# A change to a kernel

A Trainium2 kernel in raw Bass. Each change is traced through the code before it is run; then its result is given, and at the end why.

## The inputs

From the reference program:

~~~python
kernel_name = 'mk_gnn_resnorm_d4_gnn_r8_b416d5'
~~~

The reference program's inputs, by name, type and shape:

~~~text
x: float32 [6250, 48]
src: int32 [206250]
dst: int32 [206250]
edge_attr_40: float32 [206250, 40]
edge_weight: float32 [206250]
edge_weight1: float32 [206250, 1]
node_type_119: int32 [6250]
node_vec: float32 [6250]
L1_gnn_w_rel1: float32 [48, 48]
L1_gnn_w_root1: float32 [48, 48]
L1_gnn_b1: float32 [48]
L1_gnn_w_rel2: float32 [48, 48]
L1_gnn_w_root2: float32 [48, 48]
L1_gnn_b2: float32 [48]
L2_gnn_W1: float32 [48, 40]
L2_gnn_b1: float32 [48]
L2_gnn_W2: float32 [48, 48]
L2_gnn_b2: float32 [48]
L2_gnn_emb: float32 [119, 32]
L2_gnn_adaptW: float32 [32, 32]
L2_gnn_gamma: float32 [48]
L2_gnn_beta: float32 [48]
L3_gnn_W: float32 [48, 48]
L3_gnn_b: float32 [48]
~~~

## The kernel

This version passes the check below. Parts that the changes do not touch are left out, as marked.

~~~python
from contextlib import ExitStack
import concourse.bass as bass
from concourse import mybir
F32 = mybir.dt.float32
I32 = mybir.dt.int32
U32 = mybir.dt.uint32
BF16 = mybir.dt.bfloat16
F16 = mybir.dt.float16
ALU = mybir.AluOpType
ACT = mybir.ActivationFunctionType
AX = mybir.AxisListType
P = 128
H = 48
N = 6250
NT = -(-N // P)
NP = NT * P
HT = 13
LOOPS = 62
T = 2 * HT * LOOPS
EP = T * P
Q = 124
W = EP // Q
HE = HT * P
NEL = 119
G = 32
R = 40
CUTOFF = 6.0
EPS = 1e-5
BIG = 1e30
NTAB = 5
TROWS = NP + P
UW = H + 1 + G
DW = 10
DH = 64
# ... lines 35 to 39 left out
PADN = NP - 1
# ... lines 41 to 43 left out
PI = 3.141592653589793
def build(nc, x_n, dst_r, dst_c, src_c, src_f, e1_r, e1_c, ew_c, attr_t, z_f, nv_n,
          emb_t, emb, adapt_t, w_rel1, w_root1, b1, w_rel2, w_root2, b2,
          m_w1t, m_b1, m_w2t, m_b2, gamma, beta, w3, b3, out):
    xu_tab = nc.dram_tensor("xu_tab", [NP, UW], F32).ap()
    u_edges = nc.dram_tensor("u_edges", [2 * LOOPS, P, HT * G], F32).ap()
    adj = nc.dram_tensor("adj", [P, (NP + DH) * NT], BF16).ap()
    rel_f = nc.dram_tensor("rel_f", [Q, W], BF16).ap()
    sums = [nc.dram_tensor(f"sums{k}", [TROWS, H + 1], F32).ap() for k in range(NTAB)]
    max_tab = nc.dram_tensor("max_tab", [NP, 1], F32).ap()
    row_tab = nc.dram_tensor("row_tab", [NP, H], F32).ap()
    hmv_tab = nc.dram_tensor("hmv_tab", [NP, UW], F32).ap()
    hg_edges = nc.dram_tensor("hg_edges", [2 * LOOPS, P, HT * UW], F32).ap()
    with ExitStack() as ctx:
        def sb(name, shape, dt=F32):
            return ctx.enter_context(nc.sbuf_tensor(name, shape, dt))
        def sem(name):
# ... lines 61 to 67 stand in the diff
        cw_c = sb("cw_c", [P, T])
        src_i = sb("src_i", [P, T + 2 * HT], I32)
        hoff = sb("hoff", [1, Q], I32)
        coff = sb("coff", [1, Q], I32)
# ... lines 72 to 75 left out
        nv = sb("nv", [P, NT])
        iota_f = sb("iota_f", [P, 2 * P])
        iota_p = sb("iota_p", [P, 2])
# ... lines 79 to 92 left out
        gam = sb("gam", [P, H])
        bet = sb("bet", [P, H])
# ... lines 95 to 97 left out
        ev = sb("ev", [NEL, 2 * G])
        embt = sb("embt", [G, NEL])
        adt = sb("adt", [G, G])
        half_pi = sb("half_pi", [P, 1])
# ... lines 102 to 114 left out
        rel_r = sb("rel_r", [Q, W], BF16)
        bad = sb("bad", [P, 8])
        bad_1 = sb("bad_1", [P, 1])
        flag = sb("flag", [1, 1], I32)
# ... lines 119 to 125 stand in the diff
            n = 1
            for s in shape:
                n *= s
            assert at[0] + n <= WORK, (at[0] + n, WORK)
            v = work[0:rows, at[0]:at[0] + n]
            at[0] += n
            if len(shape) == 2:
                v = v.rearrange("p (a b) -> p a b", b=shape[1])
            if len(shape) == 3:
                v = v.rearrange("p (a b c) -> p a b c", b=shape[1], c=shape[2])
            return v
# ... lines 137 to 139 left out
        g_rows = carve(a, P, UW)
# ... lines 141 to 150 left out
        g_oh = carve(a, P, NP)
        g_hmv = carve([at_oh], P, NT, UW)
        a = [at_oh]
        g_dst_b = carve(a, P, W)
        g_e1_b = carve(a, P, W)
        g_pen = carve(a, P, W)
        ps = ctx.enter_context(nc.psum_tensor("ps", [P, 8 * 512], F32))
        a = [0]
        dr_i = carve(a, Q, W)
        dr_f = carve(a, Q, W)
        e1_s = carve(a, Q, W)
        rst_f = carve(a, Q, W)
        rst_b = carve(a, Q, W)
        mx_f = carve(a, Q, W)
        mx_b = carve(a, Q, W)
        v_rest = work[:, 0:NT * G].rearrange("p (a b) -> p a b", b=G)
        base_i = carve(a, P, T)
        dc_i = carve(a, P, T)
# ... lines 169 to 175 stand in the diff
        idx_st = carve(a, P, 2, HT)
        G_ring = carve(a, P, 2, HT, UW)
        G_parts = G_ring.bitcast(BF16)
# ... lines 179 to 198 left out
        hwin = [carve(a, P, 3 * UW).bitcast(BF16) for _ in range(2)]
        eq = [carve(a, P, HT, P // 2).bitcast(BF16) for _ in range(2)]
        s1t = [carve(a, 2 * H + 1, PC) for _ in range(2)]
        hg = [carve(a, P, HT, UW) for _ in range(2)]
        gate = [carve(a, P, HT, H) for _ in range(2)]
        u_s = [carve(a, P, HT, G) for _ in range(2)]
        uv = carve(a, P, HT, G)
# ... lines 206 to 210 left out
        first = carve(a, P, HT)
# ... lines 212 to 214 left out
        parts = carve(a, P, NT, 3 * H // 2).bitcast(BF16)
        cat = carve(a, P, NT, 2 * H + 1)
        cat_t = carve([a[0]], P, NT, P)
# ... lines 218 to 223 stand in the diff
        agg = carve(l_at, P, NT, H + 1)
        ld = [carve(l_at, P, NT, H + 1) for _ in range(2)]
        tc = cat[:, :, 0:H]
# ... lines 227 to 231 left out
        gw_step = sem("gw_step")
        edge_ends = sem("edge_ends")
# ... lines 234 to 239 stand in the diff
        rel_rows_made = sem("rel_rows_made")
        rel_stored = sem("rel_stored")
        zeros_made = sem("zeros_made")
        tabs_zeroed = sem("tabs_zeroed")
        ohz_made = sem("ohz_made")
        ev_mm = sem("ev_mm")
        ev_made = sem("ev_made")
        uv_mm = sem("uv_mm")
# ... lines 248 to 252 left out
        shifted = sem("shifted")
# ... lines 254 to 256 left out
        cos_arg = sem("cos_arg")
        cos_made = sem("cos_made")
# ... lines 259 to 261 left out
        win_taken = sem("win_taken")
        cleared = sem("cleared")
        carried = sem("carried")
        adj_stored = sem("adj_stored")
        store_turn = sem("store_turn")
        piece_done = sem("piece_done")
# ... lines 268 to 273 left out
        xu_made = sem("xu_made")
        xu_stored = sem("xu_stored")
# ... lines 276 to 291 left out
        dve_step = sem("dve_step")
# ... lines 293 to 348 left out
        def ps_run(bank, off, n, w):
            c = 512 * bank + off
            return ps[:, c:c + n * w].rearrange("p (a b) -> p a b", b=w)
# ... lines 352 to 355 left out
        pick_runs = [(0, 6, ps_run(5, 0, 6, UW)), (6, 6, ps_run(6, 0, 6, UW)), (12, 1, ps_run(2, 0, 1, UW))]
# ... lines 357 to 360 left out
        g_sums = ps[:, 0:NT * 64].rearrange("p (i c) -> p i c", c=64)
        part_sums = [ps[:, 1024 * h:1024 * (h + 1)].rearrange("p (w c) -> p w c", c=512) for h in range(2)]
        win_ps = [ps[:, 512 * (4 + j):512 * (4 + j) + WN] for j in range(4)]
        uv_ps = ps[:, 0:NT * 2 * G].rearrange("p (i c) -> p i c", c=2 * G)
        conv_ps = [ps[:, 512 * (3 + b):512 * (3 + b) + 10 * H].rearrange("p (a b) -> p a b", b=H) for b in range(5)]
        def read_flag(eng):
            eng.wait_ge(flag_made, 1)
            return eng.value_load(flag[0:1, 0:1], min_val=0, max_val=1)
        block = ctx.enter_context(nc.Block())
# ... lines 370 to 383 stand in the diff
                             (b1c[0:H, :], m_b1.unsqueeze(1)), (b1c[H:2 * H, :], m_b1.unsqueeze(1)),
# ... lines 385 to 392 stand in the diff
            sp.wait_ge(zeros_made, 1)
            for k in range(NTAB):
# ... lines 395 to 397 left out
            sp.wait_ge(xu_made, 1)
            sp.dma_start(xu_tab.rearrange("(i p) f -> p i f", p=P), xu).then_inc(xu_stored, 16)
            for k in range(TAIL):
                c = N * NT + k * 1024
                n = min(1024, (NP + DH) * NT - c)
                sp.dma_start(adj[:, c:c + n], zero[:, :].bitcast(BF16)[:, 0:n]).then_inc(adj_stored, 16)
            path = read_flag(sp)
            with sp.If(path < 1):
                sp.sem_inc(u_free[0], 1)
                sp.sem_inc(u_free[1], 1)
                with sp.Fori(0, LOOPS) as g:
                    for h in range(2):
                        sp.wait_ge(passes[0]["gathered"][h], (g + 1) * (16 * HT))
                        sp.dma_start(u_edges[bass.ds(g * 2 + h, 1)].rearrange("a p f -> (a p) f").rearrange("p (k f) -> p k f", f=G),
                                     G_ring[:, h, :, H + 1:UW]).then_inc(u_stored[h], 16)
# ... lines 413 to 415 left out
                        sp.wait_ge(piece_done, g * 2 + (h + 1))
# ... lines 417 to 419 left out
                        sp.dma_start(adj[:, bass.ds(c, DH * NT)], piece[h][:, 0:DH * NT]).then_inc(adj_stored, 16)
# ... lines 421 to 448 left out
            def general_rows(n, table, rows):
                sp.wait_ge(g_ready, n)
                sp.dma_start(table.rearrange("(i p) f -> p i f", p=P), rows).then_inc(g_tab, 16)
                sp.dma_start(g_dst_i.bitcast(I32), dst_c).then_inc(g_in, 16)
            with sp.If(path > 0):
                sp.wait_ge(g_ready, 1)
                sp.dma_start(g_dst_i.bitcast(I32), dst_c).then_inc(g_in, 16)
                sp.dma_start(g_e1, e1_c).then_inc(g_in, 16)
                with sp.Fori(0, Q) as q:
                    sp.wait_ge(g_seg_used, q + 1)
                    sp.sem_inc(store_turn, 1)
                    sp.dma_start(g_dst_b.bitcast(I32), dst_r[bass.ds(q, 1), :].to_broadcast([P, W])).then_inc(g_seg_in, 16)
                    sp.dma_start(g_e1_b, e1_r[bass.ds(q, 1), :].to_broadcast([P, W])).then_inc(g_seg_in, 16)
                sp.wait_ge(g_max_made, 1)
                with nc.allow_non_contiguous_dma(reason="one element per node, once"):
                    sp.dma_start(max_tab.rearrange("(i p) f -> p i f", p=P), g_max.unsqueeze(2)).then_inc(g_tab, 16)
# ... lines 465 to 471 left out
            def edge_loads(g, h):
# ... lines 473 to 476 left out
                sp.dma_start(attr_s[h][0:R, :], attr_t[:, bass.ds(n0, PC)]).then_inc(e_in[h], 16)
                sp.dma_start(attr_s[h][R:2 * R, :], attr_t[:, bass.ds(n0 + (HE - PC), PC)]).then_inc(e_in[h], 16)
                sp.dma_start(src_b[h].rearrange("p a b -> p (a b)").bitcast(I32),
                             src_f[bass.ds(n0, HE)].unsqueeze(0).to_broadcast([P, HE])).then_inc(e_in[h], 16)
                sp.dma_start(rel_b[h], rel_f.rearrange("q w -> (q w)")[bass.ds(n0, HE)].unsqueeze(0).to_broadcast([P, HE])).then_inc(e_in[h], 16)
            def u_loads(g, h):
# ... lines 483 to 485 left out
                sp.dma_start(u_s[h].rearrange("p a b -> p (a b)"),
                             u_edges[bass.ds(g * 2 + h, 1)].rearrange("a p f -> (a p) f")).then_inc(u_in[h], 16)
# ... lines 488 to 499 left out
            for k in range(NTAB):
                if k >= 2:
                    sp.wait_ge(sums_added, k - 1)
                sp.dma_start(ld[k % 2], sums[k][0:NP, :].rearrange("(i p) f -> p i f", p=P)).then_inc(sums_in[k % 2], 16)
# ... lines 504 to 510 left out
            sp.dma_start(out[0:full * P, :].rearrange("(i p) f -> p i f", p=P), X[:, 0:full, :]).then_inc(out_stored, 16)
            sp.dma_start(out[full * P:N, :], X[0:N - full * P, full, :]).then_inc(out_stored, 16)
            sp.wait_ge(out_stored, 32)
        @block.gpsimd
        def _(pool):
# ... lines 516 to 534 left out
            def general_gathers(m, table, width, tables):
                pool.wait_ge(g_tab, 16 * tables)
                with pool.Fori(0, T) as t:
                    pool.wait_ge(g_loops[m]["idx"], t + 1)
                    pool.sem_inc(pool_turn, 1)
                    pool.indirect_dma_start(g_rows[:, 0:width], None, table,
                                            bass.IndirectOffsetOnAxis(ap=g_idx_s.bitcast(U32), axis=0)).then_inc(g_loops[m]["row"], 16)
            def node_numbers(n):
                pool.wait_ge(g_ready, n)
                nc.gpsimd.iota(g_nodes.bitcast(I32), [[1, NP]], base=0, channel_multiplier=0).then_inc(g_iota, 1)
# ... lines 545 to 556 left out
            def scatter(g):
                for h in range(2):
                    pool.wait_ge(sidx_made[h], g + 1)
                    pool.wait_ge(smm_taken, g * 2 + h + 1)
                    for j in range(HT):
# ... lines 562 to 564 left out
                        pool.indirect_dma_start(sums[s % NTAB], bass.IndirectOffsetOnAxis(ap=sidx[h].bitcast(U32)[:, j:j + 1], axis=0),
# ... lines 566 to 573 left out
        def _(act):
# ... lines 575 to 577 left out
            def stage(k):
                pz = passes[k]
                def indices(g, h):
                    act.wait_ge(pz["used"][h], g + 1)
                    nc.scalar.copy(idx_st.bitcast(I32)[:, h, :], src_i[:, bass.ds(g * (2 * HT) + h * HT, HT)]).then_inc(pz["idx_ready"][h], 1)
                def columns(g, h):
                    wait(act, win_ready[h], g)
# ... lines 585 to 597 stand in the diff
                        if j == 8:
                            indices(g + h, 1 - h)
                            columns(g + 1, h)
                        c = act.value_load(toff[0:1, bass.ds(g * (2 * HT) + (h * HT + j), 1)], min_val=0, max_val=(DH - 1) * NT)
# ... lines 602 to 609 stand in the diff
                indices(0, 0)
                columns(0, 0)
                columns(0, 1)
# ... lines 613 to 618 stand in the diff
                    act.wait_ge(cat_turned, 13 * m + b + 1)
                    nc.scalar.copy(cat_t[0:K, 4 * b:4 * b + n, :].rearrange("p a b -> p (a b)"),
                                   ps[0:K, 512 * (b % 3):512 * (b % 3) + n * P]).then_inc(cat_taken, 1)
            act.wait_ge(rank_arg, 1)
# ... lines 623 to 630 stand in the diff
                stage(0)
            with act.If(path > 0):
                act.wait_ge(g_args, 1)
                nc.scalar.activation(ex_c[:, :], ex_c[:, :], ACT.Exp).then_inc(g_exps, 1)
# ... lines 635 to 640 stand in the diff
            act.wait_ge(s1_ones, 1)
            act.wait_ge(hmv_made, 1)
            def window(g, h):
                c = act.value_load(hcol[0:1, bass.ds(g * 2 + h, 1)], min_val=0, max_val=(NT - 1) * 3 * UW)
                nc.scalar.copy(hwin[h], HMV_flat[:, bass.ds(c, 6 * UW)]).then_inc(hwin_made[h], 1)
# ... lines 646 to 653 left out
            def third(g, general, first=False):
                for h in range(2):
                    wait(act, gate_mm[h], g)
                    for c in range(2):
                        act.wait_ge(z_mm, g * 4 + (2 * h + c + 1))
                        nc.scalar.activation(s1t[h][0:2 * H, c * CH:(c + 1) * CH], z_ps[c], ACT.Silu, bias=b1c[:, 0:1]).then_inc(silu_done, 1)
                    act.wait_ge(picked[h], g + 1)
                    wait(act, msg_made[h], g)
                    if general:
                        act.sem_inc(g_turn, 1)
                        nc.scalar.dma_start(hg[h].rearrange("p a b -> p (a b)"),
                                            hg_edges[bass.ds(g * 2 + h, 1)].rearrange("a p f -> (a p) f")).then_inc(g_hg_in, 16)
# ... lines 666 to 680 left out
                    elif not first:
                        take_sums(g - 1, 1)
            with act.If(path < 1):
                third(0, False, first=True)
                with act.Fori(1, LOOPS) as g:
                    third(g, False)
            with act.If(path > 0):
                third(0, True, first=True)
# ... lines 689 to 693 left out
            act.wait_ge(cat_made, 3)
            conv(2, H)
            sqrt_step(5)
# ... lines 697 to 703 stand in the diff
            for i in range(NT):
                ins = nc.tensor.matmul(uv_ps[:, i, :], ohz[:, i * P:(i + 1) * P], ev[:, :], start=True, stop=True)
            ins.then_inc(uv_mm, 1)
            pe.wait_ge(carry_out, 1)
            for c in range(4):
                ins = nc.tensor.transpose(ps[0:1, 7 * 512 + c * Q:7 * 512 + (c + 1) * Q], carry[:, c:c + 1], ident[0:Q, 0:Q])
            ins.then_inc(carry_rows, 1)
            pe.wait_ge(carry_scanned, 1)
            for c in range(2):
                ins = nc.tensor.transpose(ps[0:Q, 7 * 512 + 4 * Q + 4 * c:7 * 512 + 4 * Q + 4 * c + 1], cscan[0:1, c, :], ident[0:1, 0:1])
            nc.tensor.transpose(ps[0:1, 7 * 512:7 * 512 + P], bad_1[:, :], ident[:, :]).then_inc(carry_back, 1)
            pe.wait_ge(exp_made, 1)
            pe.wait_ge(uv_taken, 1)
            for b in range(HT):
                ins = nc.tensor.transpose(ps[:, b * P:b * P + Q], rst_b[:, b * P:(b + 1) * P], ident[0:Q, 0:Q])
            ins.then_inc(ex_turned, 1)
            def first_pass():
# ... lines 721 to 724 left out
                def window_products(g, h, j):
                    nc.tensor.matmul(win_ps[(h * HT + j) % 4], low_oh[h][:, j, :], win_oh[h][:, j, :], start=True, stop=False)
                    return pe.value_load(toff[0:1, bass.ds(g * (2 * HT) + (h * HT + j), 1)], min_val=0, max_val=(DH - 1) * NT)
                def windows(g, h, sums=None):
                    if sums:
                        pe.wait_ge(pz["oh_ready"][sums[1]], sums[0] + 1)
                        pe.wait_ge(pz["gathered"][sums[1]], (sums[0] + 1) * (16 * HT))
# ... lines 732 to 742 stand in the diff
                        if sums and 2 * j < HT:
                            tile_sums(sums[1], range(2 * j, min(2 * j + 2, HT)))
                def tile_sums(h, tiles):
# ... lines 746 to 778 left out
            def conv(m, source, K, rhs):
                pe.wait_ge(cat_made, m + 1)
                for b in range(13 + 1):
                    if b < 13:
                        if b >= 3:
                            pe.wait_ge(cat_taken, 13 * m + b - 2)
                        for i in range(4 * b, min(4 * b + 4, NT)):
                            c = 512 * (b % 3) + (i % 4) * P
                            ins = nc.tensor.transpose(ps[0:K, c:c + P], source[:, i, :], ident[:, :])
                        ins.then_inc(cat_turned, 1)
                    if b >= 1:
                        pe.wait_ge(cat_taken, 13 * m + b)
                        for i in range(4 * b - 4, min(4 * b, NT)):
                            ins = nc.tensor.matmul(conv_ps[i // 10][:, i % 10, :], cat_t[0:K, i, :], rhs, start=True, stop=True)
                ins.then_inc(conv_done, 1)
            path = read_flag(pe)
            def general_sums(m, rows, width):
                pe.wait_ge(g_ready, {G_FIRST: 2, 2: 3, 3: 4, 5: 6}[m])
                for b in range(7):
                    nc.tensor.matmul(ps[:, b * 512:(b + 1) * 512], zero[:, 0:P], zero[:, :], start=True, stop=False,
                                     skip_group_check=True)
                pe.sem_inc(g_loops[m]["mm"], 1)
                with pe.Fori(0, T) as t:
                    pe.wait_ge(g_loops[m]["row"], t * 16 + 16)
                    pe.wait_ge(g_loops[m]["oh"], t + 1)
                    for w in range(NT):
# ... lines 805 to 810 stand in the diff
            with pe.If(path > 0):
                general_sums(G_FIRST, g_wrows, AW)
# ... lines 813 to 819 left out
            def first_product(g, h):
# ... lines 821 to 826 left out
                pe.nop().then_inc(z_used[h], 1)
# ... lines 828 to 874 left out
        def _(dve):
            V = nc.vector
            n_step = [0]
            def step(ins):
                n_step[0] += 1
                ins.then_inc(dve_step, 1)
                dve.wait_ge(dve_step, n_step[0])
            def tt(o, x, y, op):
                step(V.tensor_tensor(o, x, y, op))
            def ts(o, x, s1, op0, s2=None, op1=None):
                step(V.tensor_scalar(o, x, s1, s2, op0, op1) if op1 is not None else V.tensor_scalar(o, x, s1, None, op0))
# ... lines 886 to 891 left out
            step(V.memset(HMV[:, NT, :, :], 0.0))
# ... lines 893 to 898 left out
            step(V.memset(half_pi[:, :], PI / 2))
            dve.wait_ge(consts_made, 2)
            step(V.tensor_copy(iota_f[:, :], iota_i[:, :]))
            step(V.tensor_copy(iota_p[:, :], ip_i[:, :]))
            ts(dump_i[:, :], iota_p[:, 0:1], float(NP), ALU.add)
            ts(ident[:, :], iota_f[:, 0:P], iota_p[:, 0:1], ALU.is_equal)
            step(V.tensor_copy(ident_b[:, :], ident[:, :]))
            step(V.tensor_copy(iota_b[:, :], iota_i[:, :]))
            ts(rank_w[:, 0:1], iota_p[:, 0:1], -LN3, ALU.mult, 63 * LN3, ALU.add)
            V.tensor_scalar(rank_w[:, 1:2], iota_p[:, 0:1], LN3, -63 * LN3, ALU.mult, ALU.add).then_inc(rank_arg, 1)
# ... lines 909 to 918 stand in the diff
            tt(toff[:, :].rearrange("p (q k) -> p q k", k=HT), biq[0:1, :, :], biq[0:1, :, 0].unsqueeze(2).to_broadcast([1, Q, HT]), ALU.subtract)
            ts(toff[:, :], toff[:, :], NT, ALU.mult)
            step(V.memset(coff[:, :], 0))
            tt(coff[:, 1:Q], hoff[:, 1:Q], hoff[:, 0:Q - 1], ALU.subtract)
            tt(win_c[:, 0:T], dc_i.bitcast(I32), bi, ALU.subtract)
            step(V.memset(src_i[:, T:T + 2 * HT], 0))
            step(V.memset(win_c[:, T:T + 2 * HT], 0.0))
            ts(low_c[:, 0:T].bitcast(I32), src_i[:, 0:T], 7, ALU.logical_shift_right)
            step(V.scalar_tensor_tensor(out=win_c[:, 0:T], in0=win_c[:, 0:T], scalar=float(NT), in1=low_c[:, 0:T].bitcast(I32), op0=ALU.mult, op1=ALU.add))
            ts(low_c.bitcast(I32), src_i[:, 0:T + 2 * HT], P - 1, ALU.bitwise_and)
            step(V.tensor_copy(low_c, low_c.bitcast(I32)))
            ts(base_c[:, :], bi.rearrange("p (q k) -> p q k", k=HT)[:, :, 0], -P, ALU.bitwise_and)
            tt(rel_c[:, :].rearrange("p (q k) -> p q k", k=HT), dc_i.bitcast(I32).rearrange("p (q k) -> p q k", k=HT),
               bc(base_c[:, :], HT), ALU.subtract)
# ... lines 933 to 938 stand in the diff
            step(V.tensor_copy(dr_f, dri))
            dve.wait_ge(edge_ends, 32)
# ... lines 941 to 945 left out
            tt(mx_f[:, 0:W - 1], mx_b[:, 0:W - 1], mx_b[:, 1:W], ALU.is_gt)
            step(V.tensor_reduce(bad[0:Q, 0:1], mx_f[:, 0:W - 1], AX.X, ALU.max))
            tt(bad[0:Q, 1:2], mx_b[:, W - 1:W], next_f[:, :], ALU.is_gt)
            tt(rst_f[:, 0:HT], tiles[:, :, P - 1], tiles[:, :, 0], ALU.subtract)
            step(V.tensor_reduce(bad[0:Q, 2:3], rst_f[:, 0:HT], AX.X, ALU.max))
            ts(bad[0:Q, 2:3], bad[0:Q, 2:3], float(DW - 1), ALU.is_gt)
            tt(rst_f[:, 0:HT - 1], tiles[:, 1:HT, 0], tiles[:, 0:HT - 1, 0], ALU.subtract)
            tt(rst_f[:, HT - 1:HT], next_f[:, :], tiles[:, HT - 1, 0].unsqueeze(1), ALU.subtract)
            step(V.tensor_reduce(bad[0:Q, 7:8], rst_f[:, 0:HT], AX.X, ALU.max))
            ts(bad[0:Q, 7:8], bad[0:Q, 7:8], float(DW - 1), ALU.is_gt)
            tt(bad[0:Q, 3:4], mx_b[:, W - 1:W], mx_b[:, 0:1], ALU.subtract)
            ts(bad[0:Q, 3:4], bad[0:Q, 3:4], float(DH - 1), ALU.is_gt)
            tt(bad[0:Q, 4:5], next_f[:, :], mx_b[:, 0:1], ALU.subtract)
            ts(bad[0:Q, 4:5], bad[0:Q, 4:5], float(DH), ALU.is_gt)
            ts(bad[0:1, 5:6], mx_b[0:1, 0:1], 0.0, ALU.is_gt)
# ... lines 961 to 970 stand in the diff
            d0, d1 = dr_f[:, 0:1], dr_f[:, W - 1:W]
            tt(pen[:, 0:1], prev_f[:, :], d0, ALU.not_equal)
            tt(pen[:, 1:2], next_f[:, :], d1, ALU.not_equal)
            tt(pen[:, 2:3], d0, d1, ALU.not_equal)
            ts(pen[:, :], pen[:, :], -BIG, ALU.mult)
            step(V.tensor_copy(carry[:, 0:1], mx_f[:, W - 1:W]))
# ... lines 977 to 980 left out
            step(V.tensor_copy(crow[:, :, :], ps[0:1, 7 * 512:7 * 512 + 4 * Q].rearrange("p (a b) -> p a b", b=Q)))
            step(V.memset(cscan[:, :, :], -BIG))
            step(V.tensor_tensor_scan(cst[:, 0, :], crow[:, 1, :], crow[:, 0, :], -BIG, ALU.add, ALU.max))
            step(V.tensor_tensor_scan(cst[:, 1, ::-1], crow[:, 3, ::-1], crow[:, 2, ::-1], -BIG, ALU.add, ALU.max))
# ... lines 985 to 987 left out
            step(V.tensor_reduce(bad_1[0:1, :], ps[0:1, 7 * 512:7 * 512 + P], AX.X, ALU.max))
            step(V.tensor_copy(flag[:, :], bad_1[0:1, :]))
            V.engine_nop().then_inc(flag_made, 1)
            for c in range(2):
                tt(cin[:, c:c + 1], ps[0:Q, 7 * 512 + 4 * Q + 4 * c:7 * 512 + 4 * Q + 4 * c + 1], pen[:, c:c + 1], ALU.add)
            tt(mx_f, mx_f, mx_b, ALU.max)
            for c, d in ((0, d0), (1, d1)):
# ... lines 995 to 1020 stand in the diff
                ns = 1 if k == 0 else 0
                n_fold = folds[0]
                folds[0] += 2 * LOOPS
                def fold(g, h):
                    n = (g * 2 + h + n_fold) * 3
                    dve.wait_ge(pz["used"][h], g + 2)
                    c = dve.value_load(acol[0:1, bass.ds(g * 2 + h, 1)], min_val=0, max_val=(NT - 1) * AW)
# ... lines 1028 to 1030 left out
                    else:
                        V.engine_nop().then_inc(fold_step, 1)
                    V.tensor_reduce(fold_s[h][:, :, 0:H + ns], v, AX.X, ALU.add).then_inc(fold_step, 1)
                    dve.wait_ge(fold_step, n + 2)
                    V.tensor_tensor(ACC_flat[:, bass.ds(c, 2 * AW)], ACC_flat[:, bass.ds(c, 2 * AW)],
# ... lines 1036 to 1043 left out
                def operands(g, h, first=False, last=False):
# ... lines 1045 to 1055 left out
                    if k == 0:
# ... lines 1057 to 1059 left out
                        V.tensor_tensor(gw[h], G_ring[:, h, :, 0:H + 1], bc(ex_c[:, bass.ds(t0, HT)], H + 1), ALU.mult).then_inc(gw_step, 1)
# ... lines 1061 to 1094 left out
            def take_products(k):
                def take(i, r):
# ... lines 1097 to 1099 left out
                    V.tensor_reduce(ACC_flat[:, bass.ds(i * AW, H)], v, AX.X, ALU.add).then_inc(block_summed, 1)
# ... lines 1101 to 1107 left out
            def layernorm(v, o, sq, gain=None, shift=None):
# ... lines 1109 to 1114 left out
                V.tensor_scalar(st[:, 1, :], st[:, 1, :], 1.0 / H, EPS, ALU.mult, ALU.add).then_inc(sqrt_in, 1)
# ... lines 1116 to 1127 left out
            def general_start(n, tables=True):
                V.engine_nop().then_inc(g_ready, 1)
# ... lines 1130 to 1135 left out
            def general_loop(m, index, body):
                lp = g_loops[m]
                with dve.Fori(0, T) as t:
# ... lines 1139 to 1142 left out
                    V.tensor_tensor(g_idx_s.bitcast(I32), index[:, bass.ds(t, 1)], g_zero, ALU.add).then_inc(lp["idx"], 1)
# ... lines 1144 to 1149 left out
            def first_body(t):
                one_hot_rows(t)
                dve.wait_ge(g_loops[G_FIRST]["row"], t * 16 + 16)
                V.tensor_tensor(g_wrows[:, 0:H + 1], g_rows[:, 0:H + 1], ex_c[:, bass.ds(t, 1)].to_broadcast([P, H + 1]),
                                ALU.mult).then_inc(g_loops[G_FIRST]["oh"], 1)
# ... lines 1155 to 1165 left out
            def general_first():
# ... lines 1167 to 1170 left out
                V.engine_nop().then_inc(g_seg_used, 1)
# ... lines 1172 to 1185 left out
                V.engine_nop().then_inc(g_max_made, 1)
                general_loop(G_MAX, g_dst, max_body)
                V.engine_nop().then_inc(g_args, 1)
# ... lines 1189 to 1196 left out
            with dve.If(path < 1):
                scatter_operands(0)
                V.engine_nop().then_inc(first_pass_over, 1)
# ... lines 1200 to 1202 left out
            ts(deg[:, :], ACC[:, 0:NT, H + 1], 1.0, ALU.add)
            ts(st[:, 4, :], ACC[:, 0:NT, H], 1e-30, ALU.max)
            step(V.reciprocal(st[:, 5, :], st[:, 4, :]))
            tt(ta, ACC[:, 0:NT, 0:H], bc(st[:, 5, :], H), ALU.mult)
            V.tensor_scalar(tb, ta, 0.0, None, ALU.min).then_inc(elu_in, 1)
            dve.wait_ge(elu_in, 1)
            ts(ta, ta, 0.0, ALU.max)
            dve.wait_ge(elu_out, 1)
            step(V.scalar_tensor_tensor(out=ta, in0=tb, scalar=-1.0, in1=ta, op0=ALU.add, op1=ALU.add))
            tt(ta, ta, X[:, :, :], ALU.add)
            layernorm(ta, X[:, :, :], tb)
            table_rows(X[:, :, :])
            V.engine_nop().then_inc(rows_made, 1)
            def make_cat(first):
# ... lines 1217 to 1222 stand in the diff
                general_layer(3, 2, 3)
            make_cat(True)
            dve.wait_ge(conv_done, 1)
            for b in range(5):
                n = min(10, NT - 10 * b)
                ts(HN[:, 10 * b:10 * b + n, :], conv_ps[b][:, 0:n, :], 0.0, ALU.max)
            table_rows(HN[:, :, :])
            V.engine_nop().then_inc(rows_made, 1)
# ... lines 1231 to 1236 left out
            for b in range(5):
                n = min(10, NT - 10 * b)
                tt(ta[:, 10 * b:10 * b + n, :], conv_ps[b][:, 0:n, :], X[:, 10 * b:10 * b + n, :], ALU.add)
            layernorm(ta, X[:, :, :], tb)
            tt(ta, X[:, :, :], bc(nv[:, :], H), ALU.mult)
# ... lines 1242 to 1253 left out
            V.engine_nop().then_inc(hmv_made, 1)
            def own(s, v):
                dve.wait_ge(s, v)
            def turned_one_hots(g, h):
# ... lines 1258 to 1260 left out
                V.tensor_scalar(oh_t[h][:, 1, :], rel_b[h], iota_p[:, 1:2], None, ALU.is_equal).then_inc(oht_made[h], 1)
            def equals(g, h):
# ... lines 1263 to 1265 left out
                V.tensor_tensor(eq[h], src_b[h].bitcast(I32), bc(src_i[:, bass.ds(t0, HT)], P), ALU.is_equal).then_inc(eq_made[h], 1)
            def targets(g, h):
# ... lines 1268 to 1270 left out
                V.tensor_scalar(first, smm[h][:, :, H + 1], rank_c[:, 0:1], 2.0, ALU.mult, ALU.is_gt).then_inc(idx_step, 1)
                V.tensor_copy(srcf, src_i[:, bass.ds(t0, HT)]).then_inc(idx_step, 1)
                own(idx_step, n * 4 + 2)
                V.tensor_scalar(diff, srcf, -1.0, dump_i[:, 0:1], ALU.mult, ALU.add).then_inc(idx_step, 1)
                own(idx_step, n * 4 + 3)
                V.tensor_tensor(diff2, first, diff, ALU.mult).then_inc(idx_step, 1)
# ... lines 1277 to 1281 left out
            def messages(g, h):
# ... lines 1283 to 1287 left out
                V.tensor_tensor(uv, u_s[h], hg[h][:, :, H + 1:UW], ALU.mult).then_inc(msg_step, 1)
                own(msg_step, n * 8 + 1)
                V.tensor_reduce(adp, uv, AX.X, ALU.add).then_inc(msg_step, 1)
# ... lines 1291 to 1294 left out
                V.tensor_tensor(m[:, :, 0:H], m[:, :, 0:H], hg[h][:, :, 0:H], ALU.mult).then_inc(msg_step, 1)
                V.tensor_copy(m[:, :, H], hg[h][:, :, H])
                own(msg_step, n * 8 + 4)
                V.tensor_tensor(m[:, :, 0:H], m[:, :, 0:H], bc(cw_c[:, bass.ds(t0, HT)], H), ALU.mult).then_inc(msg_step, 1)
# ... lines 1299 to 1337 left out
            V.engine_nop().then_inc(sums_used, 1)
# ... lines 1339 to 1342 left out
            V.engine_nop().then_inc(cat_made, 1)
# ... lines 1344 to 1352 left out
            V.engine_nop().then_inc(rows_made, 1)
# ... lines 1354 to 1362 left out
            V.engine_nop().then_inc(out_made, 1)
# ... lines 1364 to 1366 left out
def kernel(**inputs):
# ... lines 1368 to 1375 left out
    dst, src = pad(arr("dst"), EP, PADN), pad(arr("src"), EP, PADN)
# ... lines 1377 to 1402 left out
~~~

## The check

Each version is built for the chip and then run in the instruction-level simulator with its race detector on. The run must end, and the outputs must be finite and agree with the reference within bounds. A version can fail by a data race, a semaphore race, a deadlock, NaN or inf, wrong values, a read of memory that it has not written, or a refusal by the build. The simulator fills memory that was never written with NaN and refuses most reads of bytes that still belong to an earlier tile.

## Change 1, to the kernel above

~~~diff
--- before.py
+++ after.py
@@ -61,7 +61,9 @@
             return ctx.enter_context(nc.semaphore(name))
         X = sb("X", [P, NT, H])
         HN = sb("HN", [P, NT, H])
-        HMV = sb("HMV", [P, NT + 1, 3, UW], BF16)
+        hmv_words = sb("hmv_words", [P, (NT + 1) * 3 * UW // 2])
+        HMV_flat = hmv_words[:, :].bitcast(BF16)
+        HMV = HMV_flat.rearrange("p (a c b) -> p a c b", c=3, b=UW)
         ACC = sb("ACC", [P, NT + 1, AW])
         rel_c = sb("rel_c", [P, T])
         ex_c = sb("ex_c", [P, T])
@@ -119,7 +121,6 @@
         diff = sb("diff", [P, HT])[:, :]
         diff2 = sb("diff2", [P, HT])[:, :]
         ACC_flat = ACC[:, :, :].rearrange("p a b -> p (a b)")
-        HMV_flat = HMV[:, :, :, :].rearrange("p a c b -> p (a c b)")
         WORK = 28270
         work = sb("work", [P, WORK])
         def carve(at, rows, *shape):
@@ -169,7 +170,7 @@
         tmp_c = ACC_flat[:, 0:T]
         ohz = carve(a, NEL, NP)
         z_b = ohz
-        xu = carve([NT * G], P, NT, UW)
+        xu = hmv_words[:, 0:NT * UW].rearrange("p (a b) -> p a b", b=UW)
         prep_end = a[0]
         a = [0]
         a = [0]
@@ -218,6 +219,7 @@
         t_at = [a[0]]
         ta = carve(t_at, P, NT, H)
         tb = carve(t_at, P, NT, H)
+        ta_i, cosine = cat_t[:, :, :].rearrange("p a b -> p (a b)")[:, 0:T], cat_t[:, :, :].rearrange("p a b -> p (a b)")[:, T:2 * T]
         a[0] += NT * P
         l_at = [a[0]]
         blocks = [carve(a, P, P * NT // 2).bitcast(BF16).rearrange("p (d a) -> p d a", a=NT) for _ in range(AB)]
@@ -234,6 +236,9 @@
         pool_turn = sem("pool_turn")
         idx_step = sem("idx_step")
         msg_step = sem("msg_step")
+        edges_loaded = sem("edges_loaded")
+        types_loaded = sem("types_loaded")
+        emb_loaded = sem("emb_loaded")
         prep_loaded = sem("prep_loaded")
         wts_loaded = sem("wts_loaded")
         consts_made = sem("consts_made")
@@ -370,14 +375,17 @@
         @block.sync
         def _(sp):
             for dst, src in ((dr_i.bitcast(I32), dst_r), (e1_s, e1_r), (dc_i.bitcast(I32), dst_c),
-                             (base_i.bitcast(I32), dst_c[0:1, :].to_broadcast([P, T])),
-                             (src_i[:, 0:T], src_c), (cw_c[:, :], ew_c), (X[:, :, :], x_n), (nv[:, :], nv_n),
-                             (z_b.bitcast(I32), z_f.unsqueeze(0).to_broadcast([NEL, NP]))):
-                sp.dma_start(dst, src).then_inc(prep_loaded, 16)
+                             (base_i.bitcast(I32), dst_c[0:1, :].to_broadcast([P, T])), (src_i[:, 0:T], src_c)):
+                sp.dma_start(dst, src).then_inc(edges_loaded, 16)
+            sp.dma_start(z_b.bitcast(I32), z_f.unsqueeze(0).to_broadcast([NEL, NP])).then_inc(types_loaded, 16)
             sp.wait_ge(edges_init, 1)
             with nc.allow_non_contiguous_dma(reason="one element per row, once"):
                 sp.dma_start(prev_i[1:Q, :], dst_r[0:Q - 1, W - 1:W]).then_inc(edge_ends, 16)
                 sp.dma_start(next_i[0:Q - 1, :], dst_r[1:Q, 0:1]).then_inc(edge_ends, 16)
+            for dst, src in ((ev[:, 0:G], emb), (embt[:, :], emb_t), (adt[:, :], adapt_t)):
+                sp.dma_start(dst, src).then_inc(emb_loaded, 16)
+            for dst, src in ((X[:, :, :], x_n), (nv[:, :], nv_n), (cw_c[:, :], ew_c)):
+                sp.dma_start(dst, src).then_inc(prep_loaded, 16)
             for dst, src in ((wcat[0:H, 0, :], w_rel1), (wcat[H:2 * H, 0, :], w_root1), (wcat[2 * H:2 * H + 1, 0, :], b1.unsqueeze(0)),
                              (wcat[0:H, 1, :], w_rel2), (wcat[H:2 * H, 1, :], w_root2), (wcat[2 * H:2 * H + 1, 1, :], b2.unsqueeze(0)),
                              (w1t[0:R, 0:H], m_w1t), (w1t[R:2 * R, H:2 * H], m_w1t),
@@ -385,8 +393,7 @@
                              (w2b[0:H, 0:H], m_w2t), (w2b[H:2 * H, H:2 * H], m_w2t),
                              (w2b[2 * H:2 * H + 1, 0:H], m_b2.unsqueeze(0)), (w2b[2 * H:2 * H + 1, H:2 * H], m_b2.unsqueeze(0)),
                              (w3s[:, :], w3), (b3b[:, :], b3.unsqueeze(0).to_broadcast([P, H])),
-                             (gam[:, :], gamma.unsqueeze(0).to_broadcast([P, H])), (bet[:, :], beta.unsqueeze(0).to_broadcast([P, H])),
-                             (ev[:, 0:G], emb), (embt[:, :], emb_t), (adt[:, :], adapt_t)):
+                             (gam[:, :], gamma.unsqueeze(0).to_broadcast([P, H])), (bet[:, :], beta.unsqueeze(0).to_broadcast([P, H]))):
                 sp.dma_start(dst, src).then_inc(wts_loaded, 16)
             sp.wait_ge(rel_rows_made, 1)
             sp.dma_start(rel_f, rel_r[:, :]).then_inc(rel_stored, 16)
@@ -585,13 +592,16 @@
                     nc.scalar.copy(win_s[:, h, :], win_c[:, bass.ds(g * (2 * HT) + h * HT, HT)])
                     nc.scalar.copy(low_s[:, h, :], low_c[:, bass.ds(g * (2 * HT) + h * HT, HT)]).then_inc(stage_step, 1)
                 def windows(g, h, first=False):
+                    if not first:
+                        c = act.value_load(coff[0:1, bass.ds(g * 2 + h, 1)], min_val=0, max_val=(DH - 1) * NT)
                     if isinstance(g, int):
                         act.wait_ge(cleared, 2)
                     else:
                         act.wait_ge(adj_stored, g * 32 + 16 * (TAIL + h - 1))
                     if not first:
-                        c = act.value_load(coff[0:1, bass.ds(g * 2 + h, 1)], min_val=0, max_val=(DH - 1) * NT)
+                        act.wait_ge(win_taken, g * (2 * HT) + h * HT)
                         nc.scalar.copy(piece[h][:, 0:NT], piece[1 - h][:, bass.ds(c, NT)]).then_inc(carried, 1)
+                        act.nop().then_inc(piece_done, 1)
                     else:
                         act.nop().then_inc(carried, 1)
                     for j in range(HT):
@@ -602,8 +612,6 @@
                         act.wait_ge(win_mm, g * (2 * HT) + (h * HT + j + 1))
                         ins = nc.scalar.copy(piece[h][:, bass.ds(c, WN)], win_ps[(h * HT + j) % 4])
                         ins.then_inc(win_taken, 1)
-                    act.wait_ge(win_taken, g * (2 * HT) + (h + 1) * HT)
-                    act.nop().then_inc(piece_done, 1)
                 def both(g, first=False):
                     for h in range(2):
                         windows(g, h, first and h == 0)
@@ -613,6 +621,8 @@
                 both(0, first=True)
                 with act.Fori(1, LOOPS) as g:
                     both(g)
+                act.wait_ge(win_taken, T)
+                act.nop().then_inc(piece_done, 1)
             def conv(m, K):
                 for b in range(13):
                     n = min(4, NT - 4 * b)
@@ -623,8 +633,6 @@
             nc.scalar.activation(rank_w[:, :], rank_w[:, :], ACT.Exp).then_inc(rank_made, 1)
             act.wait_ge(shifted, 1)
             nc.scalar.activation(rst_b, mx_b, ACT.Exp).then_inc(exp_made, 1)
-            act.wait_ge(cos_arg, 1)
-            nc.scalar.activation(tmp_c, tmp_c, ACT.Sin, scale=-PI / CUTOFF, bias=half_pi[:, :]).then_inc(cos_made, 1)
             path = read_flag(act)
             with act.If(path < 1):
                 act.wait_ge(ex_taken, 1)
@@ -635,6 +643,8 @@
             act.wait_ge(elu_in, 1)
             nc.scalar.activation(tb, tb, ACT.Exp).then_inc(elu_out, 1)
             sqrt_step(1)
+            act.wait_ge(cos_arg, 1)
+            nc.scalar.activation(cosine, cosine, ACT.Sin, scale=-PI / CUTOFF, bias=half_pi[:, :]).then_inc(cos_made, 1)
             conv(0, 2 * H + 1)
             conv(1, 2 * H + 1)
             sqrt_step(2)
@@ -697,7 +707,7 @@
             sqrt_step(6)
         @block.tensor
         def _(pe):
-            pe.wait_ge(wts_loaded, 16 * 21)
+            pe.wait_ge(emb_loaded, 16 * 3)
             nc.tensor.matmul(ps[0:NEL, 7 * 512:7 * 512 + G], embt[:, :], adt[:, :], start=True, stop=True).then_inc(ev_mm, 1)
             pe.wait_ge(ev_made, 1)
             pe.wait_ge(ohz_made, 1)
@@ -732,11 +742,12 @@
                     pe.wait_ge(win_ready[h], g + 1)
                     wait(pe, win_taken, g * (2 * HT) + h * HT)
                     c = window_products(g, h, 0)
-                    pe.wait_ge(carried, g * 2 + (h + 1))
                     for j in range(HT):
                         last_c = c
                         if j + 1 < HT:
                             c = window_products(g, h, j + 1)
+                        if j == 0:
+                            pe.wait_ge(carried, g * 2 + (h + 1))
                         wait(pe, win_taken, g * (2 * HT) + (h * HT + j))
                         nc.tensor.matmul(win_ps[(h * HT + j) % 4][:, 0:NT], ident_b[:, :], piece[h][:, bass.ds(last_c, NT)],
                                          start=False, stop=True).then_inc(win_mm, 1)
@@ -805,6 +816,7 @@
                         ins = nc.tensor.matmul(g_sums[:, w, 0:width], g_oh[:, w * P:(w + 1) * P], rows[:, 0:width],
                                                start=False, stop=False, skip_group_check=True)
                     ins.then_inc(g_loops[m]["mm"], 1)
+            pe.wait_ge(wts_loaded, 16 * 18)
             with pe.If(path < 1):
                 first_pass()
                 product(0)
@@ -909,10 +921,7 @@
             dve.wait_ge(rank_made, 1)
             step(V.tensor_copy(rank_b[:, :], rank_w[:, 0:1]))
             step(V.tensor_copy(rank_c[:, :], rank_w[:, 1:2]))
-            dve.wait_ge(prep_loaded, 16 * 9)
-            V.tensor_scalar(ohz, z_b.bitcast(I32), iota_p[0:NEL, 0:1], None, ALU.is_equal).then_inc(ohz_made, 1)
-            dve.wait_ge(ev_mm, 1)
-            V.tensor_copy(ev[:, G:2 * G], ps[0:NEL, 7 * 512:7 * 512 + G]).then_inc(ev_made, 1)
+            dve.wait_ge(edges_loaded, 16 * 5)
             bi = base_i.bitcast(I32)
             biq = bi.rearrange("p (q k) -> p q k", k=HT)
             ts(hoff[:, :], biq[0:1, :, 0], NT, ALU.mult)
@@ -933,6 +942,10 @@
             ts(acol[:, :], base_c[0:1, :], AW / P, ALU.mult)
             step(V.memset(hcol[:, :], 0))
             ts(hcol[:, 0:Q], base_c[0:1, :], 3 * UW / P, ALU.mult)
+            dve.wait_ge(types_loaded, 16)
+            V.tensor_scalar(ohz, z_b.bitcast(I32), iota_p[0:NEL, 0:1], None, ALU.is_equal).then_inc(ohz_made, 1)
+            dve.wait_ge(ev_mm, 1)
+            V.tensor_copy(ev[:, G:2 * G], ps[0:NEL, 7 * 512:7 * 512 + G]).then_inc(ev_made, 1)
             dri = dr_i.bitcast(I32)
             ts(base_r[:, :], dri[:, 0:1], -P, ALU.bitwise_and)
             V.tensor_tensor(rel_r[:, :], dri, base_r[:, :].to_broadcast([Q, W]), ALU.subtract).then_inc(rel_rows_made, 1)
@@ -961,10 +974,16 @@
             tt(tmp_c[:, 0:T - 2], dc_i.bitcast(I32)[:, 2:T], dc_i.bitcast(I32)[:, 0:T - 2], ALU.is_equal)
             step(V.tensor_reduce(bad[:, 6:7], tmp_c[:, 0:T - 2], AX.X, ALU.max))
             step(V.tensor_reduce(bad_1[:, :], bad[:, :], AX.X, ALU.max))
-            step(V.memset(rst_b, -BIG))
+            dve.wait_ge(prep_loaded, 16 * 3)
+            dve.wait_ge(uv_mm, 1)
+            step(V.tensor_copy(xu[:, :, H + 1:UW], uv_ps[:, :, 0:G]))
+            step(V.tensor_copy(xu[:, :, 0:H], X[:, :, :]))
+            step(V.memset(xu[:, :, H:H + 1], 1.0))
+            V.engine_nop().then_inc(xu_made, 1)
+            step(V.memset(rst_b[:, W - 1:W], -BIG))
             tt(rst_b[:, 0:W - 1], dr_f[:, 0:W - 1], dr_f[:, 1:W], ALU.not_equal)
             ts(rst_b[:, 0:W - 1], rst_b[:, 0:W - 1], -BIG, ALU.mult)
-            step(V.memset(rst_f, -BIG))
+            step(V.memset(rst_f[:, 0:1], -BIG))
             step(V.tensor_copy(rst_f[:, 1:W], rst_b[:, 0:W - 1]))
             step(V.tensor_tensor_scan(mx_f, rst_f, e1_s, -BIG, ALU.add, ALU.max))
             step(V.tensor_tensor_scan(mx_b[:, ::-1], rst_b[:, ::-1], e1_s[:, ::-1], -BIG, ALU.add, ALU.max))
@@ -995,26 +1014,14 @@
                 ts(mx_b, dr_f, d, ALU.not_equal, -BIG, ALU.mult)
                 step(V.scalar_tensor_tensor(out=mx_f, in0=mx_b, scalar=cin[:, c:c + 1], in1=mx_f, op0=ALU.add, op1=ALU.max))
             V.tensor_tensor(mx_b, e1_s, mx_f, ALU.subtract).then_inc(shifted, 1)
-            ts(dc_i.bitcast(I32), cw_c[:, :], 0.5 / CUTOFF, ALU.mult)
-            step(V.scalar_tensor_tensor(out=tmp_c, in0=dc_i.bitcast(I32), scalar=-2 * CUTOFF, in1=cw_c[:, :], op0=ALU.mult, op1=ALU.add))
-            step(V.scalar_tensor_tensor(out=tmp_c, in0=tmp_c, scalar=-1.0, in1=tmp_c, op0=ALU.mult, op1=ALU.max))
-            ts(tmp_c, tmp_c, -CUTOFF, ALU.add)
-            V.scalar_tensor_tensor(out=tmp_c, in0=tmp_c, scalar=-1.0, in1=tmp_c, op0=ALU.mult, op1=ALU.max).then_inc(cos_arg, 1)
-            dve.wait_ge(cos_made, 1)
-            ts(tmp_c, tmp_c, -0.5, ALU.mult, 0.5, ALU.add)
-            step(V.scalar_tensor_tensor(out=cw_c[:, :], in0=cw_c[:, :], scalar=CUTOFF, in1=tmp_c, op0=ALU.is_lt, op1=ALU.mult))
-            dve.wait_ge(uv_mm, 1)
-            step(V.tensor_copy(xu[:, :, H + 1:UW], uv_ps[:, :, 0:G]))
-            step(V.tensor_copy(xu[:, :, 0:H], X[:, :, :]))
-            step(V.memset(xu[:, :, H:H + 1], 1.0))
-            V.engine_nop().then_inc(xu_made, 1)
+            dve.wait_ge(shifted, 1)
+            dve.wait_ge(xu_stored, 16)
             split([HMV[:, 0:NT, c, H + 1:UW] for c in range(3)], uv_ps[:, :, G:2 * G], v_rest)
             V.engine_nop().then_inc(uv_taken, 1)
             dve.wait_ge(ex_turned, 1)
             step(V.tensor_copy(ex_c[:, :].rearrange("p (q b) -> p b q", b=HT),
                                ps[:, 0:HT * P].rearrange("p (b q) -> p b q", q=P)[:, :, 0:Q]))
             V.memset(idx_st.rearrange("p a b -> p (a b)"), 0.0).then_inc(ex_taken, 1)
-            dve.wait_ge(xu_stored, 16)
             folds = [0]
             def scatter_operands(k):
                 pz = passes[k]
@@ -1217,6 +1224,15 @@
                 step(V.tensor_copy(cat[:, :, 0:H], ACC[:, 0:NT, 0:H]))
                 step(V.tensor_copy(cat[:, :, H:2 * H], (X if first else HN)[:, :, :]))
                 V.memset(cat[:, :, 2 * H:2 * H + 1], 1.0).then_inc(cat_made, 1)
+            periods = ta_i.bitcast(I32)
+            ts(periods, cw_c[:, :], 0.5 / CUTOFF, ALU.mult)
+            step(V.scalar_tensor_tensor(out=cosine, in0=periods, scalar=-2 * CUTOFF, in1=cw_c[:, :], op0=ALU.mult, op1=ALU.add))
+            step(V.scalar_tensor_tensor(out=cosine, in0=cosine, scalar=-1.0, in1=cosine, op0=ALU.mult, op1=ALU.max))
+            ts(cosine, cosine, -CUTOFF, ALU.add)
+            V.scalar_tensor_tensor(out=cosine, in0=cosine, scalar=-1.0, in1=cosine, op0=ALU.mult, op1=ALU.max).then_inc(cos_arg, 1)
+            dve.wait_ge(cos_made, 1)
+            ts(cosine, cosine, -0.5, ALU.mult, 0.5, ALU.add)
+            step(V.scalar_tensor_tensor(out=cw_c[:, :], in0=cw_c[:, :], scalar=CUTOFF, in1=cosine, op0=ALU.is_lt, op1=ALU.mult))
             with dve.If(path < 1):
                 take_products(0)
             with dve.If(path > 0):
~~~

### Trace

1. The hunks, in order.
 - `HMV` becomes a BF16 view of `hmv_words`, and `xu` moves from `work` into `hmv_words`.
 - `ta_i` and `cosine` are views of `cat_t`.
 - Semaphores `edges_loaded`, `types_loaded` and `emb_loaded` are added, and the loads on sync are regrouped.
 - In ACT `windows`, the `coff` load moves up, a `win_taken` wait precedes the carry, and `piece_done` is raised one window later, with one more after the loop.
 - The ACT Sin moves after `sqrt_step(1)`.
 - PE waits `emb_loaded` first and `wts_loaded` at `16 * 18` later; its `carried` wait moves behind the second window product.
 - On DVE the waits split, the one-hot `ohz` moves down, `xu` is made earlier, two memsets narrow, `shifted`/`xu_stored` waits precede `split`, and the cosine moves behind the first layernorm.

2. `hmv_words` sizes. NT = 49 and UW = 81, so 50*3*81 = 12150 BF16 elements = 6075 words, an exact division and the same 24300 bytes as before. `xu` takes words 0 to 3969. `HMV[:, NT, :, :]` starts at element 11907, word 5953, so its early zero memset does not touch `xu`. `prep_end` used `a`, which the old `xu` carve never advanced. Sizes close.

3. Can `split` overwrite `xu` while the DMA still reads it? `HMV[:, 0:NT, c, H+1:UW]` covers `xu` words. DVE now runs `dve.wait_ge(xu_stored, 16)` before `split`; one DMA increments it by 16, and the Trainium skill (DMA page) says the full 16 means all data landed. Closed. `v_rest` is words 0 to 1568 of `work`, over `dr_i` (0 to 1664), last read when `dr_f` and `rel_r` were made; the rel_r read is DVE's own and far earlier.

4. Does that earlier wait deadlock? Sync issues the store after `rel_rows_made`, `zeros_made`, the table zeroing and `xu_made`. `rel_rows_made` and `xu_made` precede the DVE wait in program order. The setter of `zeros_made` and lines 395 to 397 are left out; nothing printed makes them depend on `uv_taken`. PE then waits `uv_taken`, which DVE raises after the store. No printed cycle.

5. Load counts. `edges_loaded`: five DMAs, wait 80. `types_loaded`: one, wait 16. `emb_loaded`: three, wait 48. `prep_loaded`: X, nv, cw_c, wait 48. `wts_loaded`: 21 less the three moved = 18, wait 288. Every wait is for a full total, so no partial count can satisfy it. The embedding loads sit behind `edges_init`, which must be set before `dve.wait_ge(edge_ends, 32)`; the printed stretch from line 909 to there holds no such increment, so it lies in the early left-out setup, ahead of the `ev_mm` wait. No cycle.

6. Who writes operands before first reads? `src_i`, `dc_i`, `base_i`, `dr_i`, `e1_s`: `edges_loaded`. `z_b`: `types_loaded`, just before `ohz`. `X`: `prep_loaded`, before the `xu` copy. `cw_c` is read only after that. `ev[:, 0:G]`: PE waits `emb_loaded`; the other half by `ev_made`. Weights feed later PE work behind the new 288 wait. `b1c` is read by ACT after `z_mm`, which PE raises after that wait. Other uses of `gam` and `bet` are in left-out lines; the printed first layernorm passes no gain.

7. PSUM at the earlier `xu`. `uv_ps` spans 3136 columns, banks 0 to 6; DVE reads after `uv_mm`. PE's next writes go to bank 7 after `carry_out`, and to banks 0 to 3 only after `uv_taken`. The Ev result in bank 7 is read before `ev_made`. No collision.

8. Narrowed memsets. `rst_b` column W-1 is memset and columns 0 to W-2 are written by the compare; `rst_f` column 0 is memset and 1 to W-1 copied. All columns are covered before both scans.

9. `windows` on ACT, with piece n = 2g+h. n=0: no carry. n=1: `cleared` 2, then `win_taken` ≥ 13, carry, `piece_done` 1. n=2: `adj_stored` ≥ 16*(TAIL+1), meaning piece 0 stored, whose `piece_done` came in window 1; then `win_taken` ≥ 26, `piece_done` 2. n=60: needs 16*(TAIL+59), so pieces 0 to 58; piece 58 was released in window 59. n=123: release count 123. After the loop `win_taken` ≥ 1612 = 124*13, count 124. Sync's last wait is 61*2+2 = 124. Counts close.

10. Can the delayed release starve sync? At step n it waits `gathered`, stores u, then waits `piece_done` n+1, raised in window n+1. Even if window n needed gather n, that needs the u store of n-2, so release of n-3, raised in window n-2. Slack remains. At each `adj_stored` wait, only stores up to n-2 have been released, so another store cannot fill the count.

11. The nop is a sequencer instruction; the Trainium skill (PSUM page) warns its increment does not mean earlier engine work completed. Does sync read an unfinished piece? The preceding `win_taken` wait is on engine-attached increments of all copies into that piece; its carry columns were completed before the matmuls that raised `win_mm`. The carry in flight writes the other piece and only reads this one. Closed.

12. PE's second product before `carried`. Window 1 starts in `win_ps` slot 13%4 = 1, then 2; the next g starts at 0, then 1, the slot of s=25. The retained wait for `win_taken` ≥ g*26+h*13 precedes product 0, so every earlier window is out of PSUM. Products read only `low_oh`/`win_oh`; the identity matmul that reads `piece` still follows `carried`. Correct.

13. Cosine in `cat_t`. T = 1612, so words 0 to 3224, inside `ta`+`tb` (0 to 4704), already written just before. `cat_t` is next written by ACT after PE's `cat_turned`, which needs `cat_made`, raised after the cosine chain. ACT order is Exp, `sqrt_step(1)`, Sin, `conv(0)`; DVE order is layernorm, `cos_arg`, `cos_made`, `make_cat`. They match. `cw_c` is finished long before `messages`.

14. Forecast: no fault is found. The riskiest new access is the store of `piece[h]` released by a nop in the following window; `act.wait_ge(win_taken, g * (2 * HT) + h * HT)` closes it. What remains is in left-out waits.

Verdict before the run: it passes the check (chance of passing: 85 in 100).

### Result

The version passed the check.

## Why change 1 passed

A near version failed with a data race:

~~~text
RaceCondition: Single-core race (core 0)
WRITE(work) without proper synchronization with prior op READ(work) which is DVE instruction #95, but this WRITE is only synchronized with DVE instructions through #94.
Prior Instruction I-7478 : DVE TensorTensor wait:S[dve_step]>=85 out=[dt.float32@work_set+9984:[[28270, 124], [1, 1664]]] in=[dt.float32@work_set+3328:[[28270, 124], [1, 1664]], dt.float32@work_set+8320:[[28270, 124], [1, 1664]]] op=AluOpType.subtract  update:S[shifted]++1
Current Instruction I-7481 : DVE TensorCopy wait:S[uv_mm]>=1 out=[dt.float32@work_set+1617:[[28270, 128], [81, 49], [1, 32]]] in=[dt.float32@ps_set:[[4096, 128], [64, 49], [1, 32]]]  update:S[dve_step]++1
~~~

From that version to this one (the hunks that bear on the fault; 2 others are left out):

~~~diff
--- before.py
+++ after.py
@@ -62,5 +62,7 @@
         X = sb("X", [P, NT, H])
         HN = sb("HN", [P, NT, H])
-        HMV = sb("HMV", [P, NT + 1, 3, UW], BF16)
+        hmv_words = sb("hmv_words", [P, (NT + 1) * 3 * UW // 2])
+        HMV_flat = hmv_words[:, :].bitcast(BF16)
+        HMV = HMV_flat.rearrange("p (a c b) -> p a c b", c=3, b=UW)
         ACC = sb("ACC", [P, NT + 1, AW])
         rel_c = sb("rel_c", [P, T])
@@ -170,5 +171,5 @@
         ohz = carve(a, NEL, NP)
         z_b = ohz
-        xu = carve([NT * G], P, NT, UW)
+        xu = hmv_words[:, 0:NT * UW].rearrange("p (a b) -> p a b", b=UW)
         prep_end = a[0]
         a = [0]
@@ -974,4 +975,10 @@
             step(V.tensor_reduce(bad[:, 6:7], tmp_c[:, 0:T - 2], AX.X, ALU.max))
             step(V.tensor_reduce(bad_1[:, :], bad[:, :], AX.X, ALU.max))
+            dve.wait_ge(prep_loaded, 16 * 3)
+            dve.wait_ge(uv_mm, 1)
+            step(V.tensor_copy(xu[:, :, H + 1:UW], uv_ps[:, :, 0:G]))
+            step(V.tensor_copy(xu[:, :, 0:H], X[:, :, :]))
+            step(V.memset(xu[:, :, H:H + 1], 1.0))
+            V.engine_nop().then_inc(xu_made, 1)
             step(V.memset(rst_b[:, W - 1:W], -BIG))
             tt(rst_b[:, 0:W - 1], dr_f[:, 0:W - 1], dr_f[:, 1:W], ALU.not_equal)
@@ -1008,10 +1015,6 @@
                 step(V.scalar_tensor_tensor(out=mx_f, in0=mx_b, scalar=cin[:, c:c + 1], in1=mx_f, op0=ALU.add, op1=ALU.max))
             V.tensor_tensor(mx_b, e1_s, mx_f, ALU.subtract).then_inc(shifted, 1)
-            dve.wait_ge(prep_loaded, 16 * 3)
-            dve.wait_ge(uv_mm, 1)
-            step(V.tensor_copy(xu[:, :, H + 1:UW], uv_ps[:, :, 0:G]))
-            step(V.tensor_copy(xu[:, :, 0:H], X[:, :, :]))
-            step(V.memset(xu[:, :, H:H + 1], 1.0))
-            V.engine_nop().then_inc(xu_made, 1)
+            dve.wait_ge(shifted, 1)
+            dve.wait_ge(xu_stored, 16)
             split([HMV[:, 0:NT, c, H + 1:UW] for c in range(3)], uv_ps[:, :, G:2 * G], v_rest)
             V.engine_nop().then_inc(uv_taken, 1)
~~~

The easiest place to break is the reuse of `work` right after the DVE subtract that raises `shifted`. That instruction increments `shifted`, not `dve_step`, so no `step` wait stands between it and the next DVE instruction. In the earlier passing kernel the cosine block stood in between: its first `step` wait already covered the subtract, and so did `dve.wait_ge(cos_made, 1)`, since ACT waits `shifted`, runs Exp, then Sin, then raises `cos_made`. The change moves that block far later.

In the near version `xu` still lay in `work` at word 1568. The message names the pair. I-7478 reads `e1_s` at 3328 to 4991. I-7481, the copy into `xu[:, :, H + 1:UW]`, writes rows from 1617 up to 5536. The only wait printed on it is `uv_mm` (the `prep_loaded` wait before it covers loads alone), and DVE is ordered only through #94. The rule, from the message, is that the checker takes program order alone, with no wait or drain that covers the earlier one, as no ordering between two DVE compute instructions.

Here `xu` is a view of `hmv_words` and is made before the scans, so those writes no longer touch `e1_s`. `dve.wait_ge(shifted, 1)` then orders the subtract before later DVE writes into `work`. Sharing with `HMV` brings a new overwrite, which `dve.wait_ge(xu_stored, 16)` before `split` closes. A version with the new placement but without the `shifted` wait was not run.

On a chip. No chip run of this version is shown, and a pass in the simulator leaves that open.

The trace in hindsight. The forecast was right. Step 3 came nearest: it closed the new sharing of `hmv_words` with `xu_stored`. The trace missed that moving the cosine removed the `step` and `cos_made` waits that had ordered the subtract, and never tested the added `shifted` wait. Step 3's "far earlier" is no ordering for the `rel_r` read; the chain `rel_rows_made`, sync's store, `xu_stored` is. Step 14 named the `piece` store as riskiest, while the near run failed at `xu`. Steps 4, 5 and 10 rested partly on left-out lines (`zeros_made`, `edges_init`, the gather order); the pass settles those doubts for the simulated run.

To carry over. When a block is moved away from a reused buffer, find what its waits had also ordered, including same-engine instructions that increment a semaphore of their own instead of the step counter.
